# A change to a kernel

A Trainium2 kernel in Tile for eight cores. Each change is traced through the code before it is run; then its result is given, and at the end why.

## The inputs

From the reference program:

~~~python
kernel_name = 'mk_xattn_ffn_d1_seqx_r4_959b85'
~~~

The reference program's inputs, by name, type and shape, before any split over the cores:

~~~text
x: bfloat16 [4, 512, 256]
ctx_512: bfloat16 [4, 1024, 128]
L0_xattn_Wk: bfloat16 [256, 256]
L0_xattn_bk: bfloat16 [256]
L0_xattn_Wq: bfloat16 [256, 256]
L0_xattn_bq: bfloat16 [256]
L0_xattn_Wv: bfloat16 [256, 256]
L0_xattn_bv: bfloat16 [256]
L0_xattn_Wck: bfloat16 [128, 256]
L0_xattn_bck: bfloat16 [256]
L0_xattn_Wcq: bfloat16 [256, 256]
L0_xattn_bcq: bfloat16 [256]
L0_xattn_Wcv: bfloat16 [128, 256]
L0_xattn_bcv: bfloat16 [256]
L0_xattn_Wp: bfloat16 [256, 256]
L0_xattn_bp: bfloat16 [256]
L0_ffn_router_scale: bfloat16 [256]
L0_ffn_router_w: bfloat16 [256, 8]
L0_ffn_gating_w: bfloat16 [8, 2, 512, 256]
L0_ffn_linear_w: bfloat16 [8, 512, 256]
L0_ffn_per_expert_scale: bfloat16 [8]
~~~

## The kernel

This version passes the check below.

~~~python
from concourse import bass, mybir
from concourse.kernels.custom_comms.mesh import tile_mesh_allgather_device
from concourse.kernels.custom_comms.operand import get_peer_info
from concourse.libnrt import PhysicalAddress
F32 = mybir.dt.float32
BF = mybir.dt.bfloat16
HF = mybir.dt.float16
U32 = mybir.dt.uint32
I32 = mybir.dt.int32
AF = mybir.ActivationFunctionType
ALU = mybir.AluOpType
AX = mybir.AxisListType
GROUPS = [list(range(8))]
SHIFT_SELF = 2.0
SHIFT_CROSS = 6.0
Z_MAX = 60000.0
P_MIN = 2.0 ** -17
def input_shard_spec():
    return {
        "x": (("core_a", "core_b"), None, None),
        "ctx_512": (("core_a", "core_b"), None, None),
        "L0_ffn_gating_w": (("core_a", "core_b", "hbm"), None, None, None),
    }
def peers_of(arm):
    chip = [PhysicalAddress(arm.pa.node_id, arm.pa.rid, pnc) for pnc in range(8)]
    pas = sorted(chip, key=lambda pa: pa.to_logical())
    rank = [pa.pnc for pa in pas].index(arm.pa.pnc)
    return rank, pas
def bc(ap, dim, n):
    if not isinstance(ap, bass.AP):
        ap = ap[:]
    ap = ap.unsqueeze(dim)
    sh = list(ap.shape)
    sh[dim] = n
    return ap.broadcast_to(sh)
def kernel(tc, ins, outs):
    nc = tc.nc
    out = outs[0]
    PE, V, S, G = nc.tensor, nc.vector, nc.scalar, nc.gpsimd
    pid = nc.partition_id()
    r = pid % 2
    L = lambda n: ins["L0_xattn_" + n]
    FW = lambda n: ins["L0_ffn_" + n]
    with (
        tc.sbuf_pool(name="c", bufs=1) as c,
        tc.sbuf_pool(name="p", bufs=4) as pp,
        tc.psum_pool(name="ps", bufs=2) as psp,
        tc.psum_pool(name="pa", bufs=2) as pap,
        tc.psum_pool(name="pm", bufs=2) as pmp,
        tc.manual_schedule(engines={mybir.EngineType.PE, mybir.EngineType.Activation, mybir.EngineType.Pool}),
    ):
        def slot(dt=F32):
            return psp.tile([128, 2, 512 if dt == F32 else 1024], dt, name="s" + str(dt)[-2:], tag="s")
        def misc(dt=F32):
            return pmp.tile([128, 512 if dt == F32 else 1024], dt, name="m" + str(dt)[-2:], tag="m")
        x_sb = c.tile([128, 4, 256], BF, name="x_sb")
        xv = ins["x"][0].rearrange("(t p) d -> p t d", p=128)
        ctx_sb = c.tile([128, 8, 128], BF, name="ctx_sb")
        W = {}
        for nm in ("Wk", "Wq", "Wcq", "Wck", "Wv", "Wcv", "Wp"):
            W[nm] = c.tile([128, L(nm).shape[0] // 128, 256], BF, name=nm)
        vecs = c.tile([16, 128], BF, name="vecs")
        def ldw(eng, nm):
            eng.dma_start(out=W[nm][:], in_=L(nm).rearrange("(k p) n -> p k n", p=128))
        def ldv(eng, i, t):
            eng.dma_start(out=vecs[2 * i:2 * i + 2, :], in_=t.rearrange("(k p) -> k p", p=128))
        nc.sync.dma_start(out=x_sb[:, 0:2], in_=xv[:, 0:2])
        nc.scalar.dma_start(out=x_sb[:, 2:4], in_=xv[:, 2:4])
        ldw(nc.sync, "Wq")
        nc.scalar.dma_start(out=ctx_sb[:], in_=ins["ctx_512"][0].rearrange("(p t) d -> p t d", p=128))
        ldv(nc.sync, 0, L("bq"))
        ldw(nc.scalar, "Wk")
        ldv(nc.sync, 1, L("bk"))
        ldv(nc.sync, 2, L("bcq"))
        ldv(nc.sync, 3, L("bck"))
        ldw(nc.sync, "Wck")
        ldw(nc.sync, "Wcq")
        ldw(nc.sync, "Wv")
        bvb = c.tile([128, 2, 256], BF, name="bvb")
        nc.sync.dma_start(out=bvb[:, 0], in_=bc(L("bv"), 0, 128))
        ldw(nc.sync, "Wcv")
        nc.sync.dma_start(out=bvb[:, 1], in_=bc(L("bcv"), 0, 128))
        ldv(nc.sync, 4, FW("router_scale"))
        gw = c.tile([128, 8, 256], BF, name="gw")
        nc.sync.dma_start(out=gw[:], in_=FW("gating_w")[0].rearrange("g (b p) d -> p (g b) d", p=128))
        ldw(nc.sync, "Wp")
        xo = c.tile([128, 2, 256], BF, name="xo")
        xov = ins["x"][0].rearrange("(c p two) d -> two p c d", two=2, p=128)
        nc.sync.dma_start(out=xo[:], in_=xov[bass.ds(r, 1)].squeeze(0))
        bpb = c.tile([128, 256], BF, name="bpb")
        nc.sync.dma_start(out=bpb[:], in_=bc(L("bp"), 0, 128))
        pes = c.tile([128, 8], BF, name="pes")
        nc.sync.dma_start(out=pes[:], in_=bc(FW("per_expert_scale"), 0, 128))
        rw = c.tile([128, 2, 8], BF, name="rw")
        nc.sync.dma_start(out=rw[:], in_=FW("router_w").rearrange("(k p) e -> p k e", p=128))
        lw = c.tile([128, 8, 4, 256], BF, name="lw")
        for e in range(0, 8, 2):
            nc.sync.dma_start(out=lw[:, e:e + 2], in_=FW("linear_w")[e:e + 2].rearrange("e (b p) d -> p e b d", p=128))
        half = c.tile([128, 4], F32, name="half")
        G.memset(half[:], -0.5)
        def eye(dt, nm):
            t = c.tile([128, 128], dt, name=nm)
            G.memset(t[:], 1.0)
            G.affine_select(out=t[:], in_=t[:], pattern=[[-1, 128]], compare_op=ALU.is_equal, fill=0.0, base=0,
                            channel_multiplier=1)
            return t
        hmask = c.tile([128, 8], HF, name="hmask")
        G.memset(hmask[:], 1.0)
        G.affine_select(out=hmask[:], in_=hmask[:], pattern=[[-16, 8]], compare_op=ALU.is_ge, fill=0.0, base=0,
                        channel_multiplier=1)
        G.affine_select(out=hmask[:], in_=hmask[:], pattern=[[16, 8]], compare_op=ALU.is_ge, fill=0.0, base=15,
                        channel_multiplier=-1)
        identh = eye(HF, "identh")
        ident = eye(BF, "ident")
        hmf = c.tile([128, 8, 128], HF, name="hmf")
        S.copy(out=hmf[:], in_=bc(hmask[:], 2, 128))
        idf = c.tile([128, 128], F32, name="idf")
        msk = c.tile([128, 64], HF, name="msk")
        psA = [c.tile([128, 4, 256], HF, name=f"psA{i}") for i in range(4)]
        psB = [c.tile([128, 2, 512], HF, name=f"psB{i}") for i in range(4)]
        va = c.tile([128, 4, 16, 17], HF, name="va")
        vca = c.tile([128, 8, 16, 17], HF, name="vca")
        io8 = c.tile([128, 8], F32, name="io8")
        def late_consts():
            G.tensor_copy(out=idf[:], in_=ident[:])
            tri = c.tile([128, 128], F32, name="tri")
            G.memset(tri[:], 1.0)
            G.affine_select(out=tri[:], in_=tri[:], pattern=[[1, 128]], compare_op=ALU.is_ge, fill=0.0, base=0,
                            channel_multiplier=-1)
            G.tensor_copy(out=msk[:], in_=tri[:, bass.ds(r, 64, step=2)])
            G.memset(va[:, :, :, 16:17], 1.0)
            for t in psA:
                G.memset(t[:, :, 0:64], 0.0)
            G.memset(vca[:, :, :, 16:17], 1.0)
            for t in psB:
                G.memset(t[:, :, 0:64], 0.0)
            G.iota(io8[:], pattern=[[1, 8]], base=0, channel_multiplier=0, allow_small_or_imprecise_dtypes=True)
        zw = c.tile([128, 512], HF, name="zw")
        V.memset(zw[:], 0.0)
        wps = pap.tile([128, 512], F32, name="wps", tag="av")
        def warm(n):
            for _ in range(n):
                PE.matmul(wps[:], lhsT=zw[:, 0:128], rhs=zw[:], start=True, stop=True)
        warm(9)
        def ln_stats(src_list, nm):
            n = len(src_list)
            st = c.tile([128, n, 6], F32, name=nm + "st")
            mv = c.tile([128, n, 2], F32, name=nm + "mv")
            rs = c.tile([128, n], F32, name=nm + "rs")
            ve = c.tile([128, n], F32, name=nm + "ve")
            for t in range(n):
                V.bn_stats(out=st[:, t], in_=src_list[t])
            for t in range(n):
                V.bn_aggr(out=mv[:, t], in_=st[:, t])
            V.tensor_scalar(out=ve[:], in0=mv[:, :, 1], scalar1=1e-5, scalar2=None, op0=ALU.add)
            G.tensor_tensor(out=rs[:], in0=ve[:], in1=half[:, 0:n], op=ALU.pow)
            return mv, rs
        ln1 = [ln_stats([x_sb[:, 2 * hf + t] for t in range(2)], "l1%d" % hf) for hf in range(2)]
        late_consts()
        vps = misc(BF)
        PE.transpose(vps[:, 0:8], vecs[0:8, :], ident[0:8, 0:8])
        vec = c.tile([128, 8], F32, name="vec")
        ctxT = c.tile([128, 1024], BF, name="ctxT")
        qT = {"s": c.tile([128, 2, 256], HF, name="qTs"), "c": c.tile([128, 2, 256], HF, name="qTc")}
        qz = {"s": c.tile([128, 2, 8, 256], HF, name="qzs"), "c": c.tile([128, 2, 8, 256], HF, name="qzc")}
        kT = c.tile([128, 2, 512], HF, name="kT")
        kcT = c.tile([128, 2, 1024], HF, name="kcT")
        xn = c.tile([128, 4, 256], HF, name="xn")
        xnT = c.tile([128, 2, 512], HF, name="xnT")
        V.tensor_copy(out=vec[:], in_=vps[:, 0:8])
        def norm_half(hf):
            mv, rs = ln1[hf]
            for t in range(2):
                V.tensor_scalar(out=xn[:, 2 * hf + t], in0=x_sb[:, 2 * hf + t], scalar1=mv[:, t, 0:1],
                                scalar2=rs[:, t:t + 1], op0=ALU.subtract, op1=ALU.mult)
        def xT_half(hf):
            xps = misc(HF)
            for t in range(2):
                for kc in range(2):
                    PE.transpose(xps[:, kc * 256 + t * 128:kc * 256 + t * 128 + 128],
                                 xn[:, 2 * hf + t, kc * 128:(kc + 1) * 128], identh[:])
            V.tensor_copy(out=xnT[:, :, hf * 256:hf * 256 + 256],
                          in_=xps[:, 0:512].rearrange("p (k t) -> p k t", k=2))
        def proj_q(nm, ct, ch, meng):
            b0 = 0 if nm == "s" else 4
            qp = misc()
            for kc in range(2):
                PE.matmul(qp[:, 0:128], lhsT=W["Wq" if nm == "s" else "Wcq"][:, kc, ct * 128:(ct + 1) * 128],
                          rhs=xnT[:, kc, bass.ds(r + ch * 256, 128, step=2)], start=kc == 0, stop=kc == 1)
            V.tensor_scalar(out=qT[nm][:, ct, ch * 128:ch * 128 + 128], in0=qp[:, 0:128],
                            scalar1=vec[:, b0 + ct:b0 + ct + 1], scalar2=None, op0=ALU.add)
            hn = 4 if nm == "s" and ct == 0 and ch == 0 else 8
            for h in range(0, 8, hn):
                meng.tensor_tensor(out=qz[nm][:, ct, h:h + hn, ch * 128:ch * 128 + 128],
                                   in0=bc(qT[nm][:, ct, ch * 128:ch * 128 + 128], 1, hn), in1=hmf[:, h:h + hn],
                                   op=ALU.mult)
        def proj_k(ct, hf, eng):
            kp = misc()
            for kc in range(2):
                PE.matmul(kp[:, 0:256], lhsT=W["Wk"][:, kc, ct * 128:(ct + 1) * 128],
                          rhs=xnT[:, kc, hf * 256:hf * 256 + 256], start=kc == 0, stop=kc == 1)
            o = kT[:, ct, hf * 256:hf * 256 + 256]
            if eng is V:
                V.tensor_scalar(out=o, in0=kp[:, 0:256], scalar1=vec[:, 2 + ct:3 + ct], scalar2=None, op0=ALU.add)
            else:
                S.activation(out=o, in_=kp[:, 0:256], func=AF.Identity, bias=vec[:, 2 + ct:3 + ct])
        def proj_kc(ct, hf, eng):
            kp = misc()
            PE.matmul(kp[:], lhsT=W["Wck"][:, 0, ct * 128:(ct + 1) * 128], rhs=ctxT[:, hf * 512:(hf + 1) * 512],
                      start=True, stop=True)
            o = kcT[:, ct, hf * 512:(hf + 1) * 512]
            if eng is V:
                V.tensor_scalar(out=o, in0=kp[:], scalar1=vec[:, 6 + ct:7 + ct], scalar2=None, op0=ALU.add)
            else:
                S.activation(out=o, in_=kp[:], func=AF.Identity, bias=vec[:, 6 + ct:7 + ct])
        def ev_v(dst, vp, i):
            V.tensor_tensor(out=dst, in0=vp[:].rearrange("p (t h d) -> p t h d", t=2, d=16),
                            in1=bc(bvb[:, i].rearrange("p (h d) -> p h d", d=16), 1, 2), op=ALU.add)
        def proj_v(t0):
            vp = misc()
            for t in range(2):
                for kc in range(2):
                    PE.matmul(vp[:, t * 256:(t + 1) * 256], lhsT=xnT[:, kc, (t0 + t) * 128:(t0 + t + 1) * 128],
                              rhs=W["Wv"][:, kc], start=(kc == 0 and t == 0), stop=kc == 1, skip_group_check=True)
            ev_v(va[:, t0:t0 + 2, :, 0:16], vp, 0)
        def proj_vc(t):
            vp = misc()
            for j in range(2):
                PE.matmul(vp[:, j * 256:(j + 1) * 256], lhsT=ctxT[:, (t + j) * 128:(t + j + 1) * 128],
                          rhs=W["Wcv"][:, 0], start=j == 0, stop=True, skip_group_check=True)
            ev_v(vca[:, t:t + 2, :, 0:16], vp, 1)
        norm_half(0)
        warm(2)
        xT_half(0)
        warm(2)
        proj_q("s", 0, 0, V)
        proj_k(0, 0, S)
        warm(2)
        def ctx_T():
            cps = pap.tile([128, 1024], BF, name="cps", tag="av")
            for t in range(8):
                PE.transpose(cps[:, t * 128:(t + 1) * 128], ctx_sb[:, t], ident[:])
            S.copy(out=ctxT[:], in_=cps[:])
        def bg_front():
            ctx_T()
            yield
            proj_q("s", 1, 0, V)
            proj_k(1, 0, S)
            yield
            proj_kc(0, 0, S)
            proj_kc(0, 1, S)
            yield
            proj_q("c", 0, 0, V)
            norm_half(1)
            yield
            proj_v(0)
            yield
            proj_vc(0)
            yield
            proj_vc(2)
            yield
            xT_half(1)
            yield
            proj_vc(4)
            yield
            proj_vc(6)
            yield
            proj_q("c", 1, 0, V)
            yield
            proj_kc(1, 0, V)
            yield
            proj_kc(1, 1, V)
            yield
        def bg_late():
            for ct in range(2):
                proj_q("s", ct, 1, G)
                yield
                proj_k(ct, 1, V)
                yield
            proj_v(2)
            yield
            for ct in range(2):
                proj_q("c", ct, 1, V)
                yield
        gmine = c.tile([128, 2048], BF, name="gmine")
        gT = c.tile([128, 8, 2048], BF, name="gT")
        res = c.tile([128, 2, 256], F32, name="res")
        rws = c.tile([128, 2, 2, 8], BF, name="rws")
        def bg_w():
            for kc in range(2):
                gp = misc(BF)
                for b in range(8):
                    PE.transpose(gp[:, b * 128:b * 128 + 128], gw[:, b, kc * 128:(kc + 1) * 128], ident[:])
                V.tensor_copy(out=gmine[:, kc * 1024:(kc + 1) * 1024], in_=gp[:])
                yield
            tile_mesh_allgather_device(tc, gT[:], gmine[:], "R p f -> S p R f", replica_groups=GROUPS)
            vps = misc(BF)
            PE.transpose(vps[:, 0:10], vecs[0:10, :], ident[0:10, 0:10])
            vecb = c.tile([128, 2], BF, name="vecb")
            V.tensor_copy(out=vecb[:], in_=vps[:, 8:10])
            rwf = c.tile([128, 2, 8], F32, name="rwf")
            V.tensor_tensor(out=rwf[:], in0=rw[:], in1=bc(vecb[:, 0:2], 2, 8), op=ALU.mult)
            V.tensor_copy(out=rws[:, :, 0], in_=rwf[:])
            V.tensor_tensor(out=rws[:, :, 1], in0=rwf[:], in1=rws[:, :, 0], op=ALU.subtract)
            for ch in range(2):
                G.tensor_tensor(out=res[:, ch], in0=xo[:, ch], in1=bpb[:], op=ALU.add)
            yield
        def score(dst, nm, kt, h, k0, q0, n):
            ct, hh = h // 8, h % 8
            PE.matmul(dst, lhsT=kt[:, ct, k0 * 128:(k0 + 1) * 128], rhs=qz[nm][:, ct, hh, q0:q0 + n], start=True,
                      stop=True, skip_group_check=True)
        class Acc:
            def __init__(self, vt):
                self.t = pap.tile([128, 16, 17], F32, name="av", tag="av")
                self.vt, self.first = vt, True
            def run(self, jobs):
                for h, P, kb in jobs:
                    PE.matmul(self.t[:, h, :], lhsT=P, rhs=self.vt[:, kb, h, :], start=self.first, stop=True,
                              skip_group_check=True)
                    self.first = False
        def do_exp(o, i, shift):
            S.activation(out=o, in_=i, func=AF.Exp, scale=0.25, bias=-shift)
        def domask(pt, n):
            dv = pt[:, :, 64:192].rearrange("p h (a b) -> p h a b", a=2)
            G.tensor_tensor(out=dv, in0=dv, in1=bc(bc(msk[:], 1, 2), 1, n), op=ALU.mult)
        def unit_selfA(u):
            sl = slot()
            pt = psA[u % 4]
            hs = range(4 * u, 4 * u + 4)
            for i, h in enumerate(hs):
                o = (i % 2) * 192
                score(sl[:, i // 2, o:o + 64], "s", kT, h, 1, 64, 64)
                score(sl[:, i // 2, o + 64:o + 192], "s", kT, h, 0, 0, 128)
            do_exp(pt[:, :, 64:256].rearrange("p (a b) c -> p a b c", a=2),
                   sl[:, :, 0:384].rearrange("p a (b c) -> p a b c", b=2), SHIFT_SELF)
            domask(pt, 4)
            return [(h, pt[:, i, 128 * j:128 * j + 128], 1 - j) for i, h in enumerate(hs) for j in range(2)]
        def unit_selfB(u):
            sl = slot()
            pt = psB[u % 4]
            hs = range(2 * u, 2 * u + 2)
            for i, h in enumerate(hs):
                score(sl[:, i, 0:64], "s", kT, h, 3, 192, 64)
                score(sl[:, i, 64:192], "s", kT, h, 2, 128, 128)
                score(sl[:, i, 192:320], "s", kT, h, 0, 128, 128)
                score(sl[:, i, 320:448], "s", kT, h, 1, 128, 128)
            do_exp(pt[:, :, 64:512], sl[:, :, 0:448], SHIFT_SELF)
            domask(pt, 2)
            return [(h, pt[:, i, 128 * j:128 * j + 128], kb) for i, h in enumerate(hs)
                    for j, kb in enumerate((3, 2, 0, 1))]
        def unit_cross(ch, h):
            sl = slot()
            for k in range(8):
                score(sl[:, k // 4, (k % 4) * 128:(k % 4) * 128 + 128], "c", kcT, h, k, ch * 128, 128)
            pt = pp.tile([128, 2, 512], HF, name="pc")
            do_exp(pt[:], sl[:], SHIFT_CROSS)
            return [(h, pt[:, k // 4, (k % 4) * 128:(k % 4) * 128 + 128], k) for k in range(8)]
        rcs = c.tile([128, 4, 16], F32, name="rcs")
        def normalize(acc, nm):
            rc = rcs[:, ("s0", "c0", "s1", "c1").index(nm)]
            y = c.tile([128, 16, 16], F32, name="y" + nm)
            V.reciprocal(out=rc, in_=acc.t[:, :, 16])
            V.tensor_tensor(out=y[:], in0=acc.t[:, :, 0:16], in1=bc(rc, 2, 16), op=ALU.mult)
            return y
        ycB = c.tile([128, 16, 16], F32, name="ycB")
        yB = c.tile([128, 2, 128], F32, name="yB")
        yTB = c.tile([128, 2, 2, 128], BF, name="yTB")
        def half_norm(acc, k):
            rc = rcs[:, 3, 8 * k:8 * k + 8]
            V.reciprocal(out=rc, in_=acc.t[:, 8 * k:8 * k + 8, 16])
            V.tensor_tensor(out=ycB[:, 8 * k:8 * k + 8], in0=acc.t[:, 8 * k:8 * k + 8, 0:16], in1=bc(rc, 2, 16),
                            op=ALU.mult)
            V.tensor_tensor(out=yB[:, k], in0=ycB[:, 8 * k:8 * k + 8].rearrange("p a b -> p (a b)"),
                            in1=ys["s1"][:, 8 * k:8 * k + 8].rearrange("p a b -> p (a b)"), op=ALU.add)
        def half_T(k):
            yp = misc()
            PE.transpose(yp[:, 0:128], yB[:, k], idf[:])
            V.tensor_copy(out=yTB[:, 0, k], in_=yp[:, 0:128])
            V.tensor_tensor(out=yTB[:, 1, k], in0=yp[:, 0:128], in1=yTB[:, 0, k], op=ALU.subtract)
        x2 = c.tile([128, 2, 256], F32, name="x2")
        fT = c.tile([128, 2, 256], HF, name="fT")
        fL = c.tile([128, 2, 256], HF, name="fL")
        NBG = 5
        xs = c.tile([128, 8 - NBG, 2, 128], HF, name="xs")
        cbs = c.tile([128, 8, 128], BF, name="cbs")
        fin = c.tile([128, 2, 256], BF, name="fin")
        lnf, cws = {}, {}
        def post(ch, ys, yc):
            y = c.tile([128, 256], F32, name="y" + str(ch))
            V.tensor_tensor(out=y[:], in0=ys[:].rearrange("p a b -> p (a b)"),
                            in1=yc[:].rearrange("p a b -> p (a b)"), op=ALU.add)
            yield
            yield from post_y(ch, y[:], str(ch))
        def post_y(ch, y, n):
            Q0 = ch * 128
            yT = c.tile([128, 2, 256], BF, name="yT" + n)
            yp = misc()
            for kc in range(2):
                PE.transpose(yp[:, kc * 128:(kc + 1) * 128], y[:, kc * 128:(kc + 1) * 128], idf[:])
            V.tensor_copy(out=yT[:, 0], in_=yp[:, 0:256])
            V.tensor_tensor(out=yT[:, 1], in0=yp[:, 0:256], in1=yT[:, 0], op=ALU.subtract)
            yield
            op = misc()
            for j in range(4):
                PE.matmul(op[:, 0:256], lhsT=yT[:, j // 2, (j % 2) * 128:(j % 2) * 128 + 128], rhs=W["Wp"][:, j % 2],
                          start=j == 0, stop=j == 3)
            V.tensor_tensor(out=x2[:, ch], in0=op[:, 0:256], in1=res[:, ch], op=ALU.add)
            mv, rs = ln_stats([x2[:, ch]], "l2" + n)
            xf = c.tile([128, 256], F32, name="xf" + n)
            V.tensor_scalar(out=xf[:], in0=x2[:, ch], scalar1=mv[:, 0, 0:1], scalar2=rs[:, 0:1], op0=ALU.subtract,
                            op1=ALU.mult)
            lnf[ch] = (mv, rs)
            yield
            fp = misc()
            for kc in range(2):
                PE.transpose(fp[:, kc * 128:kc * 128 + 128], xf[:, kc * 128:(kc + 1) * 128], idf[:])
            fpv = fp[:, 0:256].rearrange("p (a b) -> p a b", a=2)
            V.tensor_copy(out=fT[:, :, Q0:Q0 + 128], in_=fpv)
            V.tensor_tensor(out=fL[:, :, Q0:Q0 + 128], in0=fpv, in1=fT[:, :, Q0:Q0 + 128], op=ALU.subtract)
            yield
        def router(ch, n=None):
            again = n is not None
            n = n or str(ch)
            Q0 = ch * 128
            mv, rs = lnf[ch]
            lp = misc()
            for j in range(4):
                PE.matmul(lp[:, 0:16], lhsT=(fT, fL)[j // 2][:, j % 2, Q0:Q0 + 128],
                          rhs=rws[:, j % 2].rearrange("p a b -> p (a b)"), start=j == 0, stop=j == 3)
            ms = c.tile([128, 2], F32, name="ms" + n)
            V.tensor_tensor(out=ms[:, 0:1], in0=rs[:], in1=rs[:], op=ALU.mult)
            V.tensor_tensor(out=ms[:, 0:1], in0=ms[:, 0:1], in1=mv[:, :, 1], op=ALU.mult)
            V.tensor_scalar(out=ms[:, 0:1], in0=ms[:, 0:1], scalar1=1e-6, scalar2=None, op0=ALU.add)
            G.tensor_tensor(out=ms[:, 1:2], in0=ms[:, 0:1], in1=half[:, 0:1], op=ALU.pow)
            lg2 = c.tile([128, 2, 8], F32, name="lg2" + n)
            lg = c.tile([128, 8], F32, name="lg" + n)
            V.tensor_copy(out=lg2[:], in_=lp[:, 0:16].rearrange("p (b e) -> p b e", b=2))
            V.tensor_tensor(out=lg[:], in0=lg2[:, 0], in1=lg2[:, 1], op=ALU.add)
            mx = c.tile([128, 8], F32, name="mx" + n)
            mi = c.tile([128, 8], U32, name="mi" + n)
            mif = c.tile([128, 2], F32, name="mif" + n)
            V.max(out=mx[:], in_=lg[:])
            dd = c.tile([128, 1], F32, name="dd" + n)
            V.tensor_tensor(out=dd[:], in0=mx[:, 0:1], in1=mx[:, 1:2], op=ALU.subtract)
            V.tensor_tensor(out=dd[:], in0=dd[:], in1=ms[:, 1:2], op=ALU.mult)
            V.max_index(out=mi[:], in_max=mx[:], in_values=lg[:])
            V.tensor_copy(out=mif[:], in_=mi[:, 0:2])
            yield
            th = c.tile([128, 1], F32, name="th" + n)
            S.activation(out=th[:], in_=dd[:], func=AF.Tanh, scale=1.0 / 32.0)
            c2 = c.tile([128, 2], F32, name="c2" + n)
            V.tensor_scalar(out=c2[:, 0:1], in0=th[:], scalar1=0.5, scalar2=0.5, op0=ALU.mult, op1=ALU.add)
            V.tensor_scalar(out=c2[:, 1:2], in0=th[:], scalar1=-0.5, scalar2=0.5, op0=ALU.mult, op1=ALU.add)
            oh = c.tile([128, 2, 8], F32, name="oh" + n)
            for k in range(2):
                V.tensor_scalar(out=oh[:, k], in0=io8[:], scalar1=mif[:, k:k + 1], scalar2=c2[:, k:k + 1],
                                op0=ALU.is_equal, op1=ALU.mult)
            cwf = c.tile([128, 8], F32, name="cwf" + n)
            V.tensor_tensor(out=cwf[:], in0=oh[:, 0], in1=oh[:, 1], op=ALU.add)
            if ch == 1 or again:
                cw = c.tile([128, 8], F32, name="cw" + n)
                V.tensor_tensor(out=cw[:], in0=cwf[:], in1=pes[:], op=ALU.mult)
                cws[ch] = cw
                yield
                return
            cw = c.tile([128, 8], BF, name="cw" + n)
            V.tensor_tensor(out=cw[:], in0=cwf[:], in1=pes[:], op=ALU.mult)
            yield
            for e0 in (4, 0):
                cb = misc()
                for e in range(4):
                    PE.matmul(cb[:, e * 128:e * 128 + 128], lhsT=cw[:, e0 + e:e0 + e + 1].broadcast_to([128, 128]),
                              rhs=ident[:], start=True, stop=True, skip_group_check=True)
                V.tensor_copy(out=cbs[:, e0:e0 + 4], in_=cb[:].rearrange("p (e t) -> p e t", e=4))
            for e in range(NBG, 8):
                G.tensor_tensor(out=xs[:, e - NBG], in0=fT[:, :, 0:128], in1=bc(cbs[:, e], 1, 2), op=ALU.mult)
            yield
        def gate(dst, e, g, hb, ch, first, scaled=True):
            for kc in range(2):
                w0 = kc * 1024 + g * 512 + hb * 128
                PE.matmul(dst, lhsT=gT[:, e, w0:w0 + 128],
                          rhs=xs[:, e - NBG, kc] if (g == 1 and ch == 0 and scaled and e >= NBG) else fT[:, kc, ch * 128:(ch + 1) * 128],
                          start=(kc == 0 and first), stop=kc == 1, skip_group_check=True)
        GA = c.tile([128, NBG, 2, 4, 128], BF, name="GA")
        def gates_bg(g):
            for e in range(NBG):
                for hp in range(2):
                    gb = misc()
                    for b in range(2):
                        gate(gb[:, b * 128:(b + 1) * 128], e, g, 2 * hp + b, 0, b == 0)
                    o, i = GA[:, e, g, 2 * hp:2 * hp + 2], gb[:, 0:256].rearrange("p (a b) -> p a b", a=2)
                    if g:
                        V.tensor_tensor(out=o, in0=i, in1=bc(cbs[:, e], 1, 2), op=ALU.mult)
                    else:
                        V.tensor_copy(out=o, in_=i)
                    yield
        def gates_direct(e, ch, scaled=True):
            gp = slot()
            for g in range(2):
                for hb in range(4):
                    gate(gp[:, g, hb * 128:(hb + 1) * 128], e, g, hb, ch, hb == 0, scaled)
            ge = pp.tile([128, 512], BF, name="ge")
            S.activation(out=ge[:], in_=gp[:, 0], func=AF.Gelu_apprx_tanh)
            a2 = pp.tile([128, 4, 128], BF, name="a2")
            V.tensor_tensor(out=a2[:].rearrange("p a b -> p (a b)"), in0=gp[:, 1], in1=ge[:], op=ALU.mult)
            return a2
        def down(dst, at, e, first, last):
            for hb in range(4):
                PE.matmul(dst, lhsT=at[:, hb], rhs=lw[:, e, hb], start=(first and hb == 0), stop=(last and hb == 3),
                          skip_group_check=True)
        def true_max_pass():
            brow = c.tile([1, 4, 256], BF, name="brow", tag="psB0")
            for i, nm in enumerate(("bq", "bk", "bcq", "bck")):
                nc.sync.dma_start(out=brow[:, i], in_=L(nm)[:].unsqueeze(0))
            ones = c.tile([1, 512], BF, name="ones")
            G.memset(ones[:], 1.0)
            jm = c.tile([128, 513], F32, name="jm", tag="va")
            G.iota(jm[:], pattern=[[1, 513]], base=-1, channel_multiplier=-2, allow_small_or_imprecise_dtypes=True)
            nmask = c.tile([128, 2, 512], F32, name="nmask", tag="gmine")
            for ch in range(2):
                V.tensor_scalar(out=nmask[:, ch], in0=jm[:, bass.ds((pid + 1) % 2, 512)], scalar1=256.0 * ch,
                                scalar2=-1e30, op0=ALU.is_gt, op1=ALU.mult)
            qf = c.tile([16, 2, 256], F32, name="qf", tag="psA3")
            kf = c.tile([16, 512], F32, name="kf", tag="psA2")
            kcf = c.tile([16, 1024], F32, name="kcf", tag="gw")
            vf = c.tile([128, 12, 16], F32, name="vf")
            sm = c.tile([128, 512], F32, name="sm", tag="psA1")
            pf = c.tile([128, 1024], F32, name="pf", tag="kcT")
            pT = c.tile([128, 8, 128], F32, name="pT", tag="vca")
            st = c.tile([128, 4], F32, name="stf")
            yf = c.tile([128, 2, 256], F32, name="yf", tag="kT")
            with tc.For_i(0, 16, 1) as h:
                hd = bass.ds(h * 16, 16)
                def proj(dst, nm, bi, src, n):
                    ps = misc()
                    for kc in range(len(src)):
                        PE.matmul(ps[0:16, 0:n], lhsT=W[nm][:, kc, hd], rhs=src[kc], start=kc == 0, stop=False)
                    PE.matmul(ps[0:16, 0:n], lhsT=brow[:, bi, hd], rhs=ones[:, 0:n], start=False, stop=True)
                    V.tensor_copy(out=dst, in_=ps[0:16, 0:n])
                own = [xnT[:, kc, bass.ds(r, 256, step=2)] for kc in range(2)]
                proj(qf[:, 0], "Wq", 0, own, 256)
                proj(qf[:, 1], "Wcq", 2, own, 256)
                proj(kf[:], "Wk", 1, [xnT[:, kc] for kc in range(2)], 512)
                for hf in range(2):
                    proj(kcf[:, hf * 512:hf * 512 + 512], "Wck", 3, [ctxT[:, hf * 512:hf * 512 + 512]], 512)
                vp = misc()
                for b in range(12):
                    o = vp[:, b * 16:b * 16 + 16]
                    if b < 4:
                        for kc in range(2):
                            PE.matmul(o, lhsT=xnT[:, kc, b * 128:b * 128 + 128], rhs=W["Wv"][:, kc, hd],
                                      start=b == 0 and kc == 0, stop=False, skip_group_check=True)
                    else:
                        PE.matmul(o, lhsT=ctxT[:, (b - 4) * 128:(b - 3) * 128], rhs=W["Wcv"][:, 0, hd], start=False,
                                  stop=False, skip_group_check=True)
                    PE.matmul(o, lhsT=ones[:, 0:128], rhs=bvb[0:1, int(b >= 4), hd], start=False, stop=True,
                              skip_group_check=True)
                V.tensor_copy(out=vf[:].rearrange("p a b -> p (a b)"), in_=vp[:, 0:192])
                for ch in range(2):
                    for typ in range(2):
                        sl = slot()
                        for i in range(typ + 1):
                            PE.matmul(sl[:, i], lhsT=qf[:, typ, ch * 128:ch * 128 + 128],
                                      rhs=(kcf if typ else kf)[:, i * 512:i * 512 + 512], start=True, stop=True)
                        if typ:
                            src = sl[:].rearrange("p a b -> p (a b)")
                        else:
                            V.tensor_tensor(out=sm[:], in0=sl[:, 0], in1=nmask[:, ch], op=ALU.add)
                            src = sm[:]
                        n = 512 * (typ + 1)
                        V.tensor_reduce(out=st[:, 0:1], in_=src, axis=AX.X, op=ALU.max)
                        V.tensor_scalar(out=st[:, 1:2], in0=st[:, 0:1], scalar1=-0.25, scalar2=None, op0=ALU.mult)
                        S.activation(out=pf[:, 0:n], in_=src, func=AF.Exp, scale=0.25, bias=st[:, 1:2])
                        V.tensor_reduce(out=st[:, 2:3], in_=pf[:, 0:n], axis=AX.X, op=ALU.add)
                        V.reciprocal(out=st[:, 3:4], in_=st[:, 2:3])
                        for b4 in range(typ + 1):
                            tp = misc()
                            for b in range(4):
                                PE.transpose(tp[:, b * 128:b * 128 + 128],
                                             pf[:, b4 * 512 + b * 128:b4 * 512 + b * 128 + 128], idf[:])
                            V.tensor_copy(out=pT[:, b4 * 4:b4 * 4 + 4].rearrange("p a b -> p (a b)"), in_=tp[:])
                        ap = misc()
                        for b in range(n // 128):
                            PE.matmul(ap[:, 0:16], lhsT=pT[:, b], rhs=vf[:, 4 * typ + b], start=b == 0,
                                      stop=b == n // 128 - 1)
                        if typ:
                            V.scalar_tensor_tensor(out=yf[:, ch, hd], in0=ap[:, 0:16], scalar=st[:, 3:4],
                                                   in1=yf[:, ch, hd], op0=ALU.mult, op1=ALU.add)
                        else:
                            V.tensor_scalar(out=yf[:, ch, hd], in0=ap[:, 0:16], scalar1=st[:, 3:4], scalar2=None,
                                            op0=ALU.mult)
            af = c.tile([128, 2, 256], F32, name="af", tag="psA0")
            for ch in range(2):
                for _ in post_y(ch, yf[:, ch], "f%d" % ch):
                    pass
                for _ in router(ch, "f%d" % ch):
                    pass
                V.tensor_copy(out=af[:, ch], in_=x2[:, ch])
            with tc.For_i(0, 8, 1) as e:
                for ch in range(2):
                    a = gates_direct(e, ch, scaled=False)
                    ob = misc()
                    down(ob[:, 0:256], a, e, True, True)
                    V.scalar_tensor_tensor(out=af[:, ch], in0=ob[:, 0:256], scalar=cws[ch][:, bass.ds(e, 1)],
                                           in1=af[:, ch], op0=ALU.mult, op1=ALU.add)
            V.tensor_copy(out=fin[:], in_=af[:])
        def run(*gens):
            for g in gens:
                yield from g
        def step():
            next(bg[0], None)
        def postA():
            pA, rt = post(0, ys["s0"], ys["c0"]), router(0)
            gts = run(gates_bg(0), gates_bg(1))
            for n in (1, 2, 3, 1):
                next(pA)
                for _ in range(n):
                    yield
            for i in range(14):
                if i in (0, 2, 6):
                    next(rt)
                next(gts, None)
                if i in (1, 7, 8, 10, 11, 12):
                    next(gts, None)
                yield
        units = [("s0", lambda u=u: unit_selfA(u)) for u in range(4)]
        units += [("c0", lambda h=h: unit_cross(0, h)) for h in range(16)]
        units += [("s1", lambda u=u: unit_selfB(u)) for u in range(8)]
        units += [("c1", lambda h=h: unit_cross(1, h)) for h in range(16)]
        bg = [run(bg_front(), bg_w(), bg_late())]
        n_unit = 0
        acc, cur, ys = None, None, {}
        def retire(p):
            nonlocal acc, cur
            key, js = p
            if key != cur:
                if cur is not None:
                    ys[cur] = normalize(acc, cur)
                    if cur == "c0":
                        for _ in bg[0]:
                            pass
                        bg[0] = postA()
                acc, cur = Acc(va if key[0] == "s" else vca), key
            acc.run(js)
            if key == "c1":
                nB[0] += 1
                if nB[0] == 8:
                    half_norm(acc, 0)
                if nB[0] == 11:
                    half_T(0)
        nB = [0]
        fifo = []
        for key, fn in units:
            fifo.append((key, fn()))
            n_unit += 1
            for _ in range(2 if n_unit <= 3 else 1):
                step()
            if len(fifo) > 2:
                retire(fifo.pop(0))
        for _ in bg[0]:
            pass
        def gates_part(gp, e, ch, pairs):
            for g, hb, first in pairs:
                gate(gp[:, g, hb * 128:(hb + 1) * 128], e, g, hb, ch, first)
        allp = [(g, hb, hb == 0) for g in range(2) for hb in range(4)]
        g5 = slot()
        retire(fifo[0])
        gates_part(g5, 5, 0, allp[0:4])
        retire(fifo[1])
        gates_part(g5, 5, 0, allp[4:8])
        accB1 = acc
        zin = c.tile([128, 4, 16], F32, name="zin")
        nkey = c.tile([128, 4, 16], F32, name="nkey")
        onef = c.tile([128, 1], HF, name="onef")
        G.memset(onef[:], 1.0)
        G.memset(nkey[:, 1:4:2], 1024.0)
        for ch in range(2):
            G.iota(nkey[:, 2 * ch], pattern=[[0, 16]], base=256 * ch + 2, channel_multiplier=2,
                   allow_small_or_imprecise_dtypes=True)
        zok = c.tile([128, 4, 16], F32, name="zok")
        nok = c.tile([128, 8], F32, name="nok")
        noks = c.tile([128, 8, 8], F32, name="noks")
        nall = c.tile([128, 1], HF, name="nall")
        nok_i = c.tile([1, 1], I32, name="nok_i")
        recv = c.tile([128, 2, 8, 256], BF, name="recv")
        ov = out.rearrange("b (c p two) d -> c p b two d", two=2, p=128)
        def gather(cc, ch):
            for arm in tc.SwitchCoreId([mybir.EngineType.Pool, mybir.EngineType.SP, mybir.EngineType.Activation] if ch else
                                       [mybir.EngineType.Pool, mybir.EngineType.SP]):
                rank, pas = peers_of(arm)
                if rank:
                    info = get_peer_info(pas[rank], pas[0])
                    cc.remote_dma(recv[:, ch, rank], fin[:, ch], remote_sem=cc.sems[ch], pid=info.peer_pid,
                                  routing_id=info.peer_routing_id, dma_engine_mask=info.peer_dma_mask)
                else:
                    cc.wait_entry_barrier(synchronizes=[recv[:, ch]])
                    inc = sum(bin(get_peer_info(pas[q], pas[0]).peer_dma_mask).count("1") for q in range(1, 8))
                    nc.sync.dma_start(out=ov[ch, :, 0, 0], in_=fin[:, ch])
                    cc.wait_inc(cc.sems[ch], inc, acquire=[recv[:, ch]])
                    rv = recv[:, ch].rearrange("p (b two) d -> p b two d", two=2)
                    nc.sync.dma_start(out=ov[ch, :, 2:4], in_=rv[:, 2:4])
                    (nc.scalar if ch else nc.sync).dma_start(out=ov[ch, :, 1], in_=rv[:, 1])
                    nc.sync.dma_start(out=ov[ch, :, 0, 1], in_=recv[:, ch, 1])
        def act_part(gp, a2, lo, hi):
            ge = pp.tile([128, 512], BF, name="ge")
            S.activation(out=ge[:, lo:hi], in_=gp[:, 0, lo:hi], func=AF.Gelu_apprx_tanh)
            V.tensor_tensor(out=a2[:].rearrange("p a b -> p (a b)")[:, lo:hi], in0=gp[:, 1, lo:hi],
                            in1=ge[:, lo:hi], op=ALU.mult)
        def check_counts(cc):
            G.tensor_tensor(out=zin[:], in0=rcs[:], in1=nkey[:], op=ALU.mult)
            G.tensor_scalar(out=zin[:], in0=zin[:], scalar1=1.0 / P_MIN, scalar2=None, op0=ALU.is_le)
            G.tensor_scalar(out=zok[:], in0=rcs[:], scalar1=1.0 / Z_MAX, scalar2=None, op0=ALU.is_gt)
            G.tensor_tensor(out=zok[:], in0=zok[:], in1=zin[:], op=ALU.mult)
            zf = zok[:].rearrange("p a b -> p (a b)")
            for n in (32, 16, 8):
                G.tensor_tensor(out=zf[:, 0:n], in0=zf[:, 0:n], in1=zf[:, n:2 * n], op=ALU.add)
            G.tensor_copy(out=nok[:], in_=zf[:, 0:8])
            cc.remote_dma_broadcast_einops(noks[:], nok[:], remote_sem=cc.sems[2], repeat="R p f -> S p R f")
            cc.wait_inc(cc.sems[2], 16, acquire=[noks[:]])
        def tail(cc):
            gel = c.tile([128, NBG, 4, 128], BF, name="gel")
            def at_mul(e):
                V.tensor_tensor(out=gel[:, e], in0=GA[:, e, 1], in1=gel[:, e], op=ALU.mult)
            def gelu_bg(lo, hi):
                S.activation(out=gel[:, lo:hi], in_=GA[:, lo:hi, 0], func=AF.Gelu_apprx_tanh)
            def gelu_of(gp):
                ge = pp.tile([128, 512], BF, name="ge")
                S.activation(out=ge[:], in_=gp[:, 0], func=AF.Gelu_apprx_tanh)
                return ge
            def mul_of(gp, ge):
                a2 = pp.tile([128, 4, 128], BF, name="a2")
                V.tensor_tensor(out=a2[:].rearrange("p a b -> p (a b)"), in0=gp[:, 1], in1=ge[:], op=ALU.mult)
                return a2
            half_norm(accB1, 1)
            ge5 = gelu_of(g5)
            g6 = slot()
            gates_part(g6, 6, 0, allp[0:4])
            half_T(1)
            gelu_bg(0, 2)
            a5 = mul_of(g5, ge5)
            gates_part(g6, 6, 0, allp[4:8])
            op = misc()
            for j in range(4):
                PE.matmul(op[:, 0:256], lhsT=yTB[:, j % 2, j // 2], rhs=W["Wp"][:, j // 2], start=j == 0, stop=j == 3)
            ge6 = gelu_of(g6)
            V.tensor_tensor(out=x2[:, 1], in0=op[:, 0:256], in1=res[:, 1], op=ALU.add)
            mv, rs = ln_stats([x2[:, 1]], "l21")
            lnf[1] = (mv, rs)
            gelu_bg(2, 4)
            g7 = slot()
            gates_part(g7, 7, 0, allp)
            ge7 = gelu_of(g7)
            at_mul(0)
            at_mul(1)
            gelu_bg(4, 5)
            oA = pap.tile([128, 256], F32, name="oA", tag="av")
            down(oA[:], a5, 5, True, False)
            down(oA[:], gel[:, 0], 0, False, False)
            xf = c.tile([128, 256], F32, name="xf1")
            V.tensor_scalar(out=xf[:], in0=x2[:, 1], scalar1=mv[:, 0, 0:1], scalar2=rs[:, 0:1], op0=ALU.subtract,
                            op1=ALU.mult)
            fp = misc()
            for kc in range(2):
                PE.transpose(fp[:, kc * 128:kc * 128 + 128], xf[:, kc * 128:(kc + 1) * 128], idf[:])
            fpv = fp[:, 0:256].rearrange("p (a b) -> p a b", a=2)
            a6 = mul_of(g6, ge6)
            V.tensor_copy(out=fT[:, :, 128:256], in_=fpv)
            down(oA[:], gel[:, 1], 1, False, False)
            V.tensor_tensor(out=fL[:, :, 128:256], in0=fpv, in1=fT[:, :, 128:256], op=ALU.subtract)
            at_mul(2)
            at_mul(3)
            rB = router(1)
            gp = slot()
            gates_part(gp, 0, 1, allp)
            ge = gelu_of(gp)
            a7 = mul_of(g7, ge7)
            next(rB)
            prev = mul_of(gp, ge)
            down(oA[:], a6, 6, False, False)
            check_counts(cc)
            next(rB)
            at_mul(4)
            accB = x2[:, 1]
            for e in range(8):
                if e < 7:
                    nxt = pp.tile([128, 4, 128], BF, name="a2")
                    halves = ((0, 1), (2, 3)) if e == 6 else ((0, 1, 2, 3),)
                    for hs in halves:
                        gp = slot()
                        gates_part(gp, e + 1, 1, [(g, hb, hb == hs[0]) for g in range(2) for hb in hs])
                        act_part(gp, nxt, hs[0] * 128, (hs[-1] + 1) * 128)
                if e == 0:
                    down(oA[:], gel[:, 2], 2, False, False)
                    down(oA[:], gel[:, 3], 3, False, False)
                if e == 1:
                    down(oA[:], a7, 7, False, False)
                    down(oA[:], gel[:, 4], 4, False, True)
                    V.tensor_tensor(out=fin[:, 0], in0=oA[:], in1=x2[:, 0], op=ALU.add)
                ob = misc()
                down(ob[:, 0:256], prev, e, True, True)
                o = fin[:, 1] if e == 7 else c.tile([128, 256], F32, name=f"accB{e % 2}")[:]
                V.scalar_tensor_tensor(out=o, in0=ob[:, 0:256], scalar=cws[1][:, e:e + 1], in1=accB, op0=ALU.mult,
                                       op1=ALU.add)
                if e == 1:
                    with nc.allow_low_precision(reason="counts up to 512 are exact in fp16"):
                        V.tensor_reduce(out=nall[:], in_=noks[:], axis=AX.XY, op=ALU.add)
                if e == 2:
                    np_ = misc()
                    PE.matmul(np_[0:1, 0:1], lhsT=nall[:], rhs=onef[:], start=True, stop=True)
                    V.tensor_copy(out=nok_i[:], in_=np_[0:1, 0:1])
                accB, prev = o, nxt
            return nc.values_load(nok_i[0:1, 0:1], min_val=0, max_val=65536)
        with tc.collective(replica_groups=GROUPS, shared_outs=[recv[:], noks[:]], sems=3) as cc:
            with tc.manual_schedule(engines={mybir.EngineType.DVE}):
                n_ok = tail(cc)
            with tc.If(n_ok >= 65536) as cmp:
                gather(cc, 0)
                gather(cc, 1)
            with cmp.Else():
                true_max_pass()
                gather(cc, 0)
                gather(cc, 1)
~~~

## The check

Each version is built for the chip and then run in the instruction-level simulator with its race detector on. The run must end, and the outputs must be finite and agree with the reference within bounds. A version can fail by a data race, a semaphore race, a deadlock, NaN or inf, wrong values, a read of memory that it has not written, or a refusal by the build. The simulator fills memory that was never written with NaN and refuses most reads of bytes that still belong to an earlier tile. Tile gives a tile its slot at its first write; tiles of one tag take their slots in the order in which the code first writes them, while other ready work may be reordered; a deadlock over slots is found when the kernel is built.

## Change 1, to the kernel above

~~~diff
--- before.py
+++ after.py
@@ -37,8 +37,6 @@
     nc = tc.nc
     out = outs[0]
     PE, V, S, G = nc.tensor, nc.vector, nc.scalar, nc.gpsimd
-    pid = nc.partition_id()
-    r = pid % 2
     L = lambda n: ins["L0_xattn_" + n]
     FW = lambda n: ins["L0_ffn_" + n]
     with (
@@ -49,6 +47,8 @@
         tc.psum_pool(name="pm", bufs=2) as pmp,
         tc.manual_schedule(engines={mybir.EngineType.PE, mybir.EngineType.Activation, mybir.EngineType.Pool}),
     ):
+        pid = nc.partition_id()
+        r = pid % 2
         def slot(dt=F32):
             return psp.tile([128, 2, 512 if dt == F32 else 1024], dt, name="s" + str(dt)[-2:], tag="s")
         def misc(dt=F32):
@@ -242,18 +242,19 @@
                 PE.transpose(cps[:, t * 128:(t + 1) * 128], ctx_sb[:, t], ident[:])
             S.copy(out=ctxT[:], in_=cps[:])
         def bg_front():
-            ctx_T()
-            yield
             proj_q("s", 1, 0, V)
             proj_k(1, 0, S)
             yield
-            proj_kc(0, 0, S)
+            ctx_T()
+            yield
+            proj_v(0)
+            yield
+            proj_kc(0, 0, V)
+            yield
+            proj_q("c", 0, 0, V)
+            yield
             proj_kc(0, 1, S)
-            yield
-            proj_q("c", 0, 0, V)
             norm_half(1)
-            yield
-            proj_v(0)
             yield
             proj_vc(0)
             yield
~~~

### Trace

1. The diff, hunk by hunk.
 - Hunk 1 deletes `pid = nc.partition_id()` and `r = pid % 2` above the `with`.
 - Hunk 2 puts both lines back inside it, before `slot`. No tile or shape changes.
 - Hunk 3 reorders `bg_front`. `proj_q("s",1,0,V)`/`proj_k(1,0,S)` come before `ctx_T()`, `proj_v(0)` moves up, `proj_kc(0,0)` goes from S to V, and `proj_kc(0,1,S)` shares a step with `norm_half(1)`. It touches PSUM tags "m" and "av", `ctxT`, `kcT`, `va`, and the timing of `vca`.

2. Hunks 1 and 2: is `pid` or `r` used before it is set? The first use of `r` is `xov[bass.ds(r, 1)]`, after the pools open, and `true_max_pass` reads `pid` later still. Between the old and new place only the lambdas `L` and `FW` are defined, and neither uses them. How the register loads of `partition_id` are placed under `manual_schedule` is not printed. The names close.

3. Counting the yields in `bg_front`.
 - Old: 1 ctx_T, 2 q/k s1, 3 kc00+kc01, 4 qc00+norm, 5 v0, 6 vc0, 7 vc2, 8 xT_half(1), 9 vc4, 10 vc6, 11 qc10, 12 kc10, 13 kc11.
 - New: 1 q/k s1, 2 ctx_T, 3 v0, 4 kc00, 5 qc00, 6 kc01+norm, 7 vc0, 8 vc2, 9 xT_half(1), 10 vc4, 11 vc6, 12 qc10, 13 kc10, 14 kc11.
 - There is one step more, so everything from vc0 onward comes one step later.

4. The driver runs `for _ in range(2 if n_unit <= 3 else 1): step()`. The steps done after unit n are therefore 2, 4, 6, 7, 8, 9, 10 for n = 1 to 7, which is n+3 from n = 3 on. The scores of unit n are traced before its own steps.

5. Do the scores find their operands?
 - s0 units u=0 and 1 use ct 0, projected before the loop. u=2 is traced with 4 steps done, and ct 1 comes from step 1.
 - The first cross unit is n=5, with 7 steps done. It needs `kcT` ct 0 (steps 4 and 6) and `qz["c"]` ct 0 (step 5).
 - Cross head 8 is n=13, with 15 steps done, and needs steps 12 to 14.
 - `bg_w` takes steps 15 to 17 and `bg_late` 18 to 24. The first `unit_selfB` is n=21 with 23 steps done, and its `qT`/`kT` work ends at step 21.
 All the score operands are in place.

6. Does `proj_v(0)` precede the first s0 retire? `if len(fifo) > 2: retire(fifo.pop(0))` first fires at n=3, after step 6, and v0 is step 3. `ctxT` is written in step 2, before kc00 and the vc steps. `cps` is traced in step 2, before `Acc` takes tag "av" at n=3, so the order wps, cps, Acc stands.

7. `proj_kc(0,0,V)` runs `V.tensor_scalar` from PSUM fp32 into SBUF fp16, with a [128,1] fp32 scalar. One PSUM input is allowed by the Trainium skill's PSUM page. Legal.

8. Does `vca` still precede its first retire? The retires go n=3: unit index 0, n=4: 1, n=5: 2, n=6: 3, n=7: index 4, which is c0 head 0. Its jobs are `(h, pt[...], k) for k in range(8)`, so `acc.run` issues matmuls with `rhs=self.vt[:, kb, h, :]` for kb 0 to 7. At n=7 ten steps are done: vc0, vc2 and vc4 have written kb 0 to 5. `proj_vc(6)`, the writer of `vca[:, 6:8, :, 0:16]`, is step 11, traced at n=8. In the old order it was step 10, just in time.

9. Does any other line fill those bytes earlier? `late_consts` only does `G.memset(vca[:, :, :, 16:17], 1.0)`, which is column 16. Columns 0 to 15 of kb 6 and 7 have no writer before this read. Dependencies follow the traced order, so the later `ev_v` becomes a write after the read, and waits for it. PE is in `manual_schedule`, so the matmul cannot slide behind `proj_vc(6)` either. The read is of unwritten SBUF on every schedule.

10. Could the fallback hide it? The bytes would be NaN, column 16 would still sum correctly, so `rcs` stays finite and the count check need not notice. `acc.t[:, 0, 0:16]` would carry NaN through `normalize` into `x2`. Nothing repairs it.

11. Weighing: the scores, the `pid` move and the V evacuation close. The certain fault is the matmul of c0 head 0 reading `vca` blocks 6 and 7 one step before they are written. NaN in the output is its consequence, so the unwritten read is met first. The forecast is failure by reading memory never written.

Verdict before the run: it reads memory that it has not written, or goes out of bounds (chance of passing: 3 in 100).

### Result

The version read memory that it had not written, or went out of bounds.

~~~text
concourse.bass_interp.WorkerFailure: Worker process crashed during simulation: 1 (exit code 1), 2 (exit code 1), 3 (exit code 1), 4 (exit code 1), 5 (exit code 1), 6 (exit code 1), 7 (exit code 1), 8 (exit code 1)
Worker 1 raised RuntimeError: Attempt to read data for sbuf tensor vca_186 (id: 39) accessed memory that's partially uninitialized
(The other workers' errors are in this exception's `raised`, and on stderr.)
~~~

## Trying a fix

Steps 8 and 9 found it: the message's `vca_186` is the tile `vca`, partially uninitialized in kb 6 and 7 at c0 head 0. The repair can return `proj_vc(6)` to step 10; joining the new step of `proj_kc(0, 0, V)` to the next keeps the change's order and engine.

~~~diff
--- before.py
+++ after.py
@@ -251,5 +251,4 @@
             yield
             proj_kc(0, 0, V)
-            yield
             proj_q("c", 0, 0, V)
             yield
~~~

With 13 steps again, `proj_vc(6)` is step 10, traced at n=7 before the first c0 retire. `kcT` ct 0 is complete at step 5 and cross head 0 is scored with 7 steps done; `bg_w` and `bg_late` regain their old places. The joined step holds two "m" tiles in turn, as the old step 3 did. The moved `pid` could still hide a second fault, but the build and the run got past it. Chance of passing: 92 in 100.

The patched version passed the check.

The run confirms the count for the simulator; the patched version was not run on a chip. The patch cures the fault, for block writes again precede the read, and gives up only the split between `proj_kc(0, 0, V)` and `proj_q("c", 0, 0, V)`. In the changed order, for instance, `xT_half(1)` and its yield could move behind `proj_vc(6)`, which makes `proj_vc(4)` step 9 and `proj_vc(6)` step 10; that version was not run. No run tested the `pid` move alone.

## Why change 1 failed

The deciding rule is that Tile takes dependencies from the order in which the code writes the accesses: a read written ahead of its producer gets no dependency on it, and the later write waits instead. Before the change only the step count protected these lines.

A chip would be harmed: head 0 would use whatever SBUF held for two of eight context blocks. Not run.

The trace in hindsight. Step 8 decided it, and the recount agrees, as it does for steps 3, 4 and 5. Step 9 rightly excludes `late_consts`.

Step 2 left open the placement of the `partition_id` register loads; the patched version keeps that move, so the check accepts it there. It also keeps `proj_kc(0, 0, V)`. The NaN path of step 10 was not reached, because the run stopped at the read.

To carry over. When background work stepped by a generator gains a yield or is reordered, recount how many steps have run before each consumer is traced, and compare that with the step that writes the last block it reads.
